# A change to a kernel

A Trainium2 kernel in Tile for eight cores. Each change is traced through the code before it is run; then its result is given, and at the end why.

## The inputs

From the reference program:

~~~python
kernel_name = 'mk_seq_postln_d1_jaxref_r4_790da4'
~~~

The reference program's inputs, by name, type and shape, before any split over the cores:

~~~text
L0_attn_x: bfloat16 [2, 2048, 256]
L0_attn_norm_w: bfloat16 [256]
L0_attn_norm_b: bfloat16 [256]
L0_attn_in_proj_w: bfloat16 [1024, 256]
L0_attn_conv_w: bfloat16 [512, 1, 4]
L0_attn_conv_b: bfloat16 [512]
L0_attn_x_proj_w: bfloat16 [33, 512]
L0_attn_dt_w: bfloat16 [512, 1]
L0_attn_dt_b: bfloat16 [512]
L0_attn_A_log: bfloat16 [512, 16]
L0_attn_D_skip: bfloat16 [512]
L0_attn_out_proj_w: bfloat16 [256, 512]
L0_ffn_router_w: bfloat16 [256, 8]
L0_ffn_router_b: bfloat16 [8]
L0_ffn_w1: bfloat16 [8, 256, 1024]
L0_ffn_b1: bfloat16 [8, 1024]
L0_ffn_w2: bfloat16 [8, 1024, 256]
L0_ffn_b2: bfloat16 [8, 256]
~~~

## The kernel

This version passes the check below.

~~~python
import numpy as np
import ml_dtypes
from concourse import mybir
import concourse.bass as bass
F = mybir.dt.float32
B = mybir.dt.bfloat16
A = mybir.ActivationFunctionType
O = mybir.AluOpType
ALL = [list(range(8))]
NP = 4
T = 128
CAP = 640
NE = 8
def input_shard_spec():
    return {}
def _consts():
    ident = np.eye(128, dtype=np.float32)
    tri = np.triu(np.ones((128, 128), np.float32))
    red = np.zeros((128, 256), np.float32)
    for dd in range(8):
        red[dd * 16:dd * 16 + 16, 120 + dd] = 1
    ind = np.zeros((128, 4, 128), np.float32)
    for q in range(4):
        ind[q, q, :] = 1
    ones = np.ones((128, 128), np.float32)
    one32 = np.zeros((128, 128), np.float32)
    one32[32] = 1
    c = np.concatenate([ident, 2 * ident, tri, ones, red, ind.reshape(128, -1), one32], 1)
    return c.astype(ml_dtypes.bfloat16)
def _percore():
    t = np.zeros((8, 128, 160), np.float32)
    for r in range(8):
        t[r, :, 0] = 1.0 if r > 0 else 0.0
        for q in range(r):
            t[r, q, 32:160] = 1.0
    return t.astype(ml_dtypes.bfloat16)
def kernel(tc, ins, outs):
    nc = tc.nc
    v, s, g, pe = nc.vector, nc.scalar, nc.gpsimd, nc.tensor
    I = {k[3:] if k.startswith("L0_") else k: a[tuple(slice(None) for _ in a.shape)] for k, a in ins.items()}
    pid = nc.sync.partition_id()
    cdram = nc.inline_tensor(_consts(), name="ctab")
    pdram = nc.inline_tensor(_percore(), name="ptab")
    from contextlib import ExitStack
    with ExitStack() as st:
        cp = st.enter_context(tc.sbuf_pool(name="const", bufs=1))
        wk = st.enter_context(tc.sbuf_pool(name="work", bufs=2))
        sc = st.enter_context(tc.sbuf_pool(name="scan", bufs=3))
        pc3 = st.enter_context(tc.sbuf_pool(name="piece", bufs=4))
        tp = st.enter_context(tc.sbuf_pool(name="tmp", bufs=1))
        ps_gen = st.enter_context(tc.psum_pool(name="psg", bufs=6))
        ps_y = st.enter_context(tc.psum_pool(name="psy", bufs=1))
        ps_o = st.enter_context(tc.psum_pool(name="pso", bufs=1))
        with tc.manual_schedule(engines={mybir.EngineType.Activation}):
            _body(tc, nc, I, outs, pid, cdram, pdram, cp, wk, sc, pc3, tp, ps_gen, ps_y, ps_o)
def _body(tc, nc, I, outs, pid, cdram, pdram, cp, wk, sc, pc3, tp, ps_gen, ps_y, ps_o):
    v, s, g, pe = nc.vector, nc.scalar, nc.gpsimd, nc.tensor
    def setE():
        s.preload_act_table_set("natural_log_exp_and_others")
    def setG():
        s.preload_act_table_set("gelu_and_others")
    setE()
    xf = I["attn_x"].flatten_outer_dims()
    xv = xf.rearrange("(p r t) d -> p r t d", p=NP, r=8)
    ct = cp.tile([128, 4 * 128 + 256 + 512 + 128], B, name="ct")
    ident, ident2, tri, ones = (ct[:, k * 128:(k + 1) * 128] for k in range(4))
    red = ct[:, 512:768]
    ind = ct[:, 768:1280].rearrange("p (q c) -> p q c", q=4)
    one32 = ct[:, 1280:1408]
    x_sb = cp.tile([128, NP, 256], B, name="x_sb")
    xh_sb = cp.tile([NP * 3, 256], B, name="xh_sb")
    vb = cp.tile([128, 16], B, name="vb")
    cw_b = cp.tile([128, 4, 4], B, name="cw_b")
    cbr = cp.tile([1, 512], B, name="cbr")
    dtr = cp.tile([1, 2, 512], B, name="dtr")
    al_b = cp.tile([128, 4, 2], B, name="al_b")
    pt = cp.tile([128, 160], B, name="pt")
    wi_n = wk.tile([128, 8, 256], B, name="wi_n", tag="oa", bufs=1)
    xw_n = wk.tile([33, 512], B, name="xw_n", tag="dl")
    wo_n = [wk.tile([128, 4, 128], B, name="wo_n", tag="hs", bufs=6) for _ in range(2)]
    wiv = I["attn_in_proj_w"].rearrange("(a p) d -> p a d", p=128)
    nc.scalar.dma_start(ct[:, :128], cdram[:, :128])
    nc.scalar.dma_start(wi_n[:, :4], wiv[:, :4])
    nc.sync.dma_start(x_sb[:, 0, :], xv[0, bass.ds(pid, 1), :, :].rearrange("o t d -> t (o d)"))
    nc.scalar.dma_start(vb[:, 0:2], I["attn_norm_w"].rearrange("(k p) -> p k", p=128))
    nc.scalar.dma_start(vb[:, 2:4], I["attn_norm_b"].rearrange("(k p) -> p k", p=128))
    nc.scalar.dma_start(cw_b[:], I["attn_conv_w"].rearrange("(a p) o k -> p a (o k)", p=128))
    prev = (pid + 7) % 8
    nc.sync.dma_start(xh_sb[0:3, :], xv[0, bass.ds(prev, 1), 125:128, :].rearrange("o t d -> (o t) d"))
    for p in range(1, NP):
        nc.sync.dma_start(xh_sb[3 * p:3 * p + 3, :], xf[bass.ds(pid * 128 + (p * 1024 - 3), 3), :])
    nc.sync.dma_start(x_sb[:, 1:, :], xv[1:, bass.ds(pid, 1), :, :].rearrange("p o t d -> t (p o) d"))
    nc.sync.dma_start(pt[:], pdram[bass.ds(pid, 1), :, :].rearrange("o p c -> p (o c)"))
    nc.scalar.dma_start(ct[:, 128:512], cdram[:, 128:512])
    nc.scalar.dma_start(wi_n[:, 4:], wiv[:, 4:])
    nc.scalar.dma_start(cbr[:], I["attn_conv_b"].rearrange("(o c) -> o c", o=1))
    nc.scalar.dma_start(xw_n[:], I["attn_x_proj_w"])
    g.dma_start(dtr[:, 0, :], I["attn_dt_w"].rearrange("c o -> o c"))
    g.dma_start(dtr[:, 1, :], I["attn_dt_b"].rearrange("(o c) -> o c", o=1))
    g.dma_start(vb[:, 4:8], I["attn_D_skip"].rearrange("(k p) -> p k", p=128))
    al = I["attn_A_log"].rearrange("(a s b d) n -> s (d n) a b", a=4, s=8, b=2)
    for b in range(2):
        nc.sync.dma_start(al_b[:, :, b], al[bass.ds(pid, 1), :, :, b].rearrange("o p a -> p (o a)"))
    g.dma_start(ct[:, 512:], cdram[:, 512:])
    for b in range(2):
        g.dma_start(wo_n[b][:], I["attn_out_proj_w"][b * 128:(b + 1) * 128, :].rearrange("p (a c) -> p a c", a=4))
    rw = cp.tile([128, 2, NE], B, name="rw")
    g.dma_start(rw[:], I["ffn_router_w"].rearrange("(k p) e -> p k e", p=128))
    rb = cp.tile([1, NE], B, name="rb")
    g.dma_start(rb[:], I["ffn_router_b"].rearrange("(o e) -> o e", o=1))
    bb = cp.tile([128, 2048], B, name="bb")
    g.memset(bb[:], 0.0)
    b1 = bb[:].rearrange("q (e h m) -> q e h m", e=NE, h=2)
    b2 = bb[:].rearrange("q (e d) -> q e d", e=NE)
    g.dma_start(b1[0:4], I["ffn_b1"].rearrange("e (h q m) -> q e h m", h=2, q=4))
    g.dma_start(b2[32:33], I["ffn_b2"].rearrange("(o e) d -> o e d", o=1))
    w1 = cp.tile([128, NE, 2, 1024], B, name="w1")
    w2 = cp.tile([128, NE, 8, 256], B, name="w2")
    pmask = pt[:, 0:1]
    ltsel = pt[:8, 32:160]
    def load_weights(c):
        e, w = 2 * (c % 4), c // 4
        if w == 0:
            nc.scalar.dma_start(w1[:, e:e + 2].rearrange("p e k h -> p (e k) h"),
                                I["ffn_w1"][e:e + 2].rearrange("e (k p) h -> p (e k) h", p=128))
        else:
            nc.scalar.dma_start(w2[:, e:e + 2].rearrange("p e q d -> p (e q) d"),
                                I["ffn_w2"][e:e + 2].rearrange("e (q p) d -> p (e q) d", p=128))
    for c in range(2):
        load_weights(c)
    eps = cp.tile([128, 1], F, name="eps")
    v.memset(eps[:], 1e-5)
    def tr_ps(shape):
        return ps_gen.tile(shape, B, name="g")
    def layer_stats(dst, src, P):
        st6 = wk.tile([P, 6], F, name="st6")
        v.bn_stats(st6[:], src)
        v.bn_aggr(dst, st6[:])
    mv = cp.tile([128, NP + 1, 2], F, name="mv")
    rs = cp.tile([128, NP + 1], F, name="rs")
    v.memset(mv[:], 1.0)
    layer_stats(mv[:, 0, :], x_sb[:, 0, :], 128)
    layer_stats(mv[:NP * 3, NP, :], xh_sb[:], NP * 3)
    s.activation(rs[:, 0:1], mv[:, 0, 1:2], A.Ln, bias=eps[:])
    s.activation(rs[:, 0:1], rs[:, 0:1], A.Exp, scale=-0.5)
    for p in range(1, NP):
        layer_stats(mv[:, p, :], x_sb[:, p, :], 128)
    s.activation(rs[:, 1:], mv[:, 1:, 1], A.Ln, bias=eps[:])
    s.activation(rs[:, 1:], rs[:, 1:], A.Exp, scale=-0.5)
    vf = cp.tile([128, 4], F, name="vf")
    v.tensor_copy(vf[:], vb[:, 0:4])
    nw, nb = vf[:, 0:2], vf[:, 2:4]
    xnh = cp.tile([NP * 3, 256], B, name="xnh")
    hT = cp.tile([128, 2, NP * 3], B, name="hT")
    def halo():
        v.tensor_scalar(xnh[:], xh_sb[:], mv[:NP * 3, NP, 0:1], rs[:NP * 3, NP:NP + 1], O.subtract, O.mult)
        ph = tr_ps([128, 2, 16])
        for k in range(2):
            pe.transpose(ph[:, k, :NP * 3], xnh[:, k * 128:(k + 1) * 128], ident[:NP * 3, :NP * 3])
        for k in range(2):
            v.tensor_scalar(hT[:, k, :], ph[:, k, :NP * 3], nw[:, k:k + 1], nb[:, k:k + 1], O.mult, O.add)
        for p in (0, 2):
            v.tensor_tensor(hT[:, :, 3 * p:3 * p + 3], hT[:, :, 3 * p:3 * p + 3], pmask[:, :, None].broadcast_to([128, 2, 3]), O.mult)
    PIECE = [dict() for _ in range(NP)]
    def preA(p):
        d = PIECE[p]
        xn = wk.tile([128, 256], B, name="xn")
        v.tensor_scalar(xn[:], x_sb[:, p, :], mv[:, p, 0:1], rs[:, p:p + 1], O.subtract, O.mult)
        pw = tr_ps([128, 2, 128])
        for k in range(2):
            pe.transpose(pw[:, k, :], xn[:, k * 128:(k + 1) * 128], ident)
        xT = wk.tile([128, 2, 131], B, name="xT")
        for k in range(2):
            s.activation(xT[:, k, 3:131], pw[:, k, :], A.Identity, bias=nb[:, k:k + 1], scale=nw[:, k:k + 1])
        yield
        v.tensor_copy(xT[:, :, 0:3], hT[:, :, 3 * p:3 * p + 3])
        xi = wk.tile([128, 4, 131], B, name="xi")
        for a2 in range(2):
            pi = ps_gen.tile([128, 2, 131], F, name="g")
            for b in range(2):
                a = 2 * a2 + b
                for k in range(2):
                    pe.matmul(pi[:, b], wiT[:, k, a * 128:(a + 1) * 128], xT[:, k], start=(b == 0 and k == 0), stop=(b == 1 and k == 1))
            s.activation(xi[:, 2 * a2:2 * a2 + 2], pi[:], A.Copy)
        yield
        pcv = ps_gen.tile([128, 4, 128], F, name="g")
        for a in range(4):
            for k in range(4):
                pe.matmul(pcv[:, a], diag[:, 4 * a + k, :], xi[:, a, k:k + 128], start=(a == 0 and k == 0), stop=False)
            pe.matmul(pcv[:, a], cbr[:, a * 128:(a + 1) * 128], ones[0:1, :], start=False, stop=a == 3)
        th = wk.tile([128, 4, 128], B, name="th")
        s.activation(th[:], pcv[:], A.Tanh)
        xc = wk.tile([128, 4, 128], B, name="xc")
        v.scalar_tensor_tensor(xc[:], th[:], 1.0, pcv[:], O.add, O.mult)
        yield
        pz = ps_gen.tile([128, 4, 128], F, name="g")
        for a in range(4):
            for k in range(2):
                pe.matmul(pz[:, a], wiT[:, k, 512 + a * 128:512 + (a + 1) * 128], xT[:, k, 3:131], start=(a == 0 and k == 0), stop=(a == 3 and k == 1))
        thz = wk.tile([128, 4, 128], B, name="thz", tag="th")
        s.activation(thz[:], pz[:], A.Tanh)
        sz = pc3.tile([128, 4, 128], B, name="sz")
        v.scalar_tensor_tensor(sz[:], thz[:], 1.0, pz[:], O.add, O.mult)
        yield
        px0 = ps_gen.tile([1, 128], F, name="g")
        for a in range(4):
            pe.matmul(px0[:], xwT[:, a, 0:1], xc[:, a], start=a == 0, stop=a == 3)
        xr = wk.tile([1, 128], B, name="xr")
        v.tensor_copy(xr[:], px0[:])
        bc = wk.tile([128, 2, 128], B, name="bc")
        pb = ps_gen.tile([128, 2, 128], F, name="g")
        for w in range(2):
            for a in range(4):
                pe.matmul(pb[:, w], wx[:, a, w, :], xc[:, a], start=(w == 0 and a == 0), stop=(w == 1 and a == 3))
        v.tensor_copy(bc[:], pb[:])
        d.update(xc=xc, xr=xr, bc=bc, sz=sz)
    early = [preA(0), preA(1)]
    setG()
    next(early[0])
    halo()
    next(early[1])
    wiT = cp.tile([128, 2, 1024], B, name="wiT")
    for hh in range(2):
        for k in range(2):
            pw = tr_ps([128, 4, 128])
            for a in range(4):
                pe.transpose(pw[:, a, :], wi_n[:, hh * 4 + a, k * 128:(k + 1) * 128], ident)
            v.tensor_scalar(wiT[:, k, hh * 512:(hh + 1) * 512], pw[:].rearrange("p a c -> p (a c)"), 1.0 if hh == 0 else 0.5, None, O.mult)
    v.tensor_scalar(cw_b[:], cw_b[:], 0.5, None, O.mult)
    diag = cp.tile([128, 16, 128], B, name="diag")
    v.tensor_tensor(diag[:], ident[:, None, :].broadcast_to([128, 16, 128]),
                    cw_b[:].rearrange("p a k -> p (a k)")[:, :, None].broadcast_to([128, 16, 128]), O.mult)
    v.tensor_scalar(cbr[:], cbr[:], 0.5, None, O.mult)
    xwT = cp.tile([128, 4, 33], B, name="xwT")
    px = tr_ps([128, 4, 64])
    for a in range(4):
        pe.transpose(px[:, a, :33], xw_n[:, a * 128:(a + 1) * 128], ident[:33, :33])
    v.tensor_copy(xwT[:], px[:, :, :33])
    wx = cp.tile([128, 4, 2, 128], B, name="wx")
    for q in range(2):
        for a in range(4):
            g.tensor_copy(wx[:, a, q, :].rearrange("p (d n) -> p d n", d=8),
                          xwT[:, a, None, 1 + 16 * q:17 + 16 * q].broadcast_to([128, 8, 16]))
    An = cp.tile([128, 8], F, name="An")
    woT = cp.tile([128, 4, 256], B, name="woT")
    def late_prep():
        s.activation(An[:], al_b[:].rearrange("p a b -> p (a b)"), A.Exp)
        v.tensor_scalar(An[:], An[:], -1.0, None, O.mult)
        for b in range(2):
            pw = tr_ps([128, 4, 128])
            for a in range(4):
                pe.transpose(pw[:, a, :], wo_n[b][:, a, :], ident)
            v.tensor_copy(woT[:, :, b * 128:(b + 1) * 128], pw[:])
    def preB(p):
        d = PIECE[p]
        xc, xr, bc = d["xc"], d["xr"], d["bc"]
        pv = ps_gen.tile([128, 4, 128], F, name="g")
        for a in range(4):
            pe.matmul(pv[:, a], dtr[:, 0, a * 128:(a + 1) * 128], xr[:], start=a == 0, stop=False)
            pe.matmul(pv[:, a], dtr[:, 1, a * 128:(a + 1) * 128], ones[0:1, :], start=False, stop=a == 3)
        ex = wk.tile([128, 4, 128], F, name="ex", bufs=1)
        s.activation(ex[:], pv[:], A.Abs)
        s.activation(ex[:], ex[:], A.Exp, scale=-1.0)
        s.activation(ex[:], ex[:], A.Ln, bias=1.0)
        dl = wk.tile([128, 4, 128], B, name="dl")
        v.scalar_tensor_tensor(dl[:], pv[:], 0.0, ex[:], O.max, O.add)
        dxs = wk.tile([128, 4, 128], B, name="dxs")
        v.tensor_tensor(dxs[:], dl[:], xc[:], O.mult)
        bca = pc3.tile([128, 8, 2, 128], B, name="bca", bufs=3)
        dla = pc3.tile([64, 8, 128], B, name="dla", bufs=2)
        dxa = pc3.tile([64, 8, 128], B, name="dxa", bufs=2)
        with tc.collective(replica_groups=ALL, shared_outs=[bca[:], dla[:], dxa[:]], sems=3) as cc:
            i0 = cc.remote_dma_broadcast_einops(bca[:].rearrange("p r q t -> p r (q t)"), bc[:].rearrange("p q t -> p (q t)"),
                                                remote_sem=cc.sems[0], repeat="R p f -> S p R f")
            pat = dict(rearrange="R (S j) a f -> S (a j) R f", sizes={"S": 8, "j": 16})
            i1 = cc.remote_dma_broadcast_einops(dla[:], dl[:], remote_sem=cc.sems[1], **pat)
            i2 = cc.remote_dma_broadcast_einops(dxa[:], dxs[:], remote_sem=cc.sems[2], **pat)
            cc.wait_inc(cc.sems[0], i0, acquire=[bca[:]])
            cc.wait_inc(cc.sems[1], i1, acquire=[dla[:]])
            cc.wait_inc(cc.sems[2], i2, acquire=[dxa[:]])
        xcD = pc3.tile([128, 4, 128], B, name="xcD")
        g.tensor_tensor(xcD[:], xc[:], vb[:, 4:8, None].broadcast_to([128, 4, 128]), O.mult)
        d.update(bca=bca, dla=dla, dxa=dxa, xcD=xcD)
    WL = [(0, 3), (0, 5), (0, 7), (1, 1), (1, 4), (1, 7)]
    def scanE(p):
        d = PIECE[p]
        d["da"], d["b"] = [], []
        for i in range(8):
            dx = sc.tile([128, 8, 128], B, name="dx")
            nc.sync.dma_start(dx[:].rearrange("p r t -> p (r t)"),
                              d["dxa"][8 * i:8 * i + 8].rearrange("p r t -> p (r t)")[:, None].broadcast_to([8, 16, 1024]))
            da = sc.tile([128, 1024], B, name="da", bufs=9)
            nc.sync.dma_start(da[:], d["dla"][8 * i:8 * i + 8].rearrange("p r t -> p (r t)")[:, None].broadcast_to([8, 16, 1024]))
            s.activation(da[:], da[:], A.Exp, scale=An[:, i:i + 1])
            if (p, i) in WL:
                load_weights(2 + WL.index((p, i)))
            b = sc.tile([128, 1024], B, name="b")
            eng = g if i % 8 != 7 else v
            eng.tensor_tensor(b[:].rearrange("p (r t) -> p r t", r=8), dx[:], d["bca"][:, :, 0, :], O.mult)
            d["da"].append(da)
            d["b"].append(b)
    hlast = [None] * 8
    def scanD(p):
        d = PIECE[p]
        py = ps_y.tile([128, 8, 64], F, name="py")
        for i in range(8):
            h_ = sc.tile([128, 1024], B, name="h", bufs=2)
            v.tensor_tensor_scan(h_[:], d["da"][i][:], d["b"][i][:], 0.0 if p % 2 == 0 else hlast[i], O.mult, O.add)
            if p % 2 == 0:
                hlast[i] = cp.tile([128, 1], F, name=f"hl{p}_{i}")[:]
                g.tensor_copy(hlast[i], h_[:, 1023:1024])
            hc = sc.tile([128, 8, 128], B, name="hc", bufs=2)
            v.tensor_tensor(hc[:], h_[:].rearrange("p (r t) -> p r t", r=8), d["bca"][:, :, 1, :], O.mult)
            for h in range(2):
                pe.matmul(py[:], red[:, 120 - 8 * i - 64 * h:248 - 8 * i - 64 * h], hc[:, :, 64 * h:64 * h + 64], start=(i == 0 and h == 0), stop=(i == 7 and h == 1))
        d["py"] = py
    cnts = []
    def post1(p):
        d = PIECE[p]
        ysb = wk.tile([128, 8, 64], B, name="ysb", bufs=1)
        v.tensor_copy(ysb[:], d["py"][:])
        ya = wk.tile([128, 8, 64], B, name="ya", bufs=1)
        with tc.collective(replica_groups=ALL, shared_outs=[ya[:]], sems=1) as cc:
            (r0,) = cc.sems
            inc = cc.remote_dma_broadcast_einops(
                ya[:], ysb[:], remote_sem=r0, rearrange="R (c j) S t -> S (R j) c t", sizes={"j": 16})
            cc.wait_inc(r0, inc, acquire=[ya[:]])
        gt = wk.tile([128, 4, 128], B, name="gt")
        for h in range(2):
            v.tensor_tensor(gt[:, :, 64 * h:64 * h + 64], ya[:, 4 * h:4 * h + 4, :], d["xcD"][:, :, 64 * h:64 * h + 64], O.add)
        v.tensor_tensor(gt[:], gt[:], d["sz"][:], O.mult)
        pa = ps_gen.tile([128, 256], F, name="g")
        for a in range(4):
            pe.matmul(pa[:], gt[:, a, :], woT[:, a, :], start=a == 0, stop=False)
        pe.matmul(pa[:], ident2, x_sb[:, p, :], start=False, stop=True)
        mvp = wk.tile([128, 2], F, name="mvp")
        layer_stats(mvp[:], pa[:], 128)
        r1 = wk.tile([128, 1], F, name="r1")
        s.activation(r1[:], mvp[:, 1:2], A.Ln, bias=eps[:])
        s.activation(r1[:], r1[:], A.Exp, scale=-0.5)
        x1 = wk.tile([128, 256], B, name="x1")
        v.tensor_scalar(x1[:], pa[:], mvp[:, 0:1], r1[:], O.subtract, O.mult)
        pw = tr_ps([128, 2, 128])
        for k in range(2):
            pe.transpose(pw[:, k, :], x1[:, k * 128:(k + 1) * 128], ident)
        x1T = wk.tile([128, 2, 128], B, name="x1T")
        v.tensor_copy(x1T[:], pw[:])
        pl_ = ps_gen.tile([128, NE], F, name="g")
        for k in range(2):
            pe.matmul(pl_[:], x1T[:, k, :], rw[:, k, :], start=k == 0, stop=False)
        pe.matmul(pl_[:], ones[0:1, :], rb[:], start=False, stop=True)
        lg = wk.tile([128, NE], F, name="lg")
        v.tensor_copy(lg[:], pl_[:])
        m8 = wk.tile([128, 8], F, name="m8")
        v.max(m8[:], lg[:])
        mk = wk.tile([128, NE], B, name="mk")
        v.tensor_scalar(mk[:], lg[:], m8[:, 1:2], None, O.is_ge)
        pcn = ps_gen.tile([1, NE], F, name="g")
        pe.matmul(pcn[:], ones[:, 0:1], mk[:], start=True, stop=True)
        cn = wk.tile([1, NE], B, name="cn")
        v.tensor_copy(cn[:], pcn[:])
        ca = cp.tile([8, NE], B, name=f"ca{p}")
        with tc.collective(replica_groups=ALL, shared_outs=[ca[:]], sems=1) as cc:
            (r0,) = cc.sems
            inc = cc.remote_dma_broadcast_einops(ca[:], cn[:], remote_sem=r0, repeat="R o e -> S (R o) e")
            cc.wait_inc(r0, inc, acquire=[ca[:]])
        cnts.append(ca)
        d.update(x1=x1, x1T=x1T, m8=m8, lg=lg, mk=mk, ca=ca)
    def post2(p):
        d = PIECE[p]
        m8, lg, mk, ca = d["m8"], d["lg"], d["mk"], d["ca"]
        nm = wk.tile([128, 1], F, name="nm")
        v.tensor_scalar(nm[:], m8[:, 0:1], -1.0, None, O.mult)
        sm = wk.tile([128, 1], F, name="sm")
        ge = wk.tile([128, NE], F, name="ge")
        s.activation(ge[:], lg[:], A.Exp, bias=nm[:], accum_out=sm[:])
        rc = wk.tile([128, 1], F, name="rc")
        v.reciprocal(rc[:], sm[:])
        gm = wk.tile([128, NE], F, name="gm")
        v.scalar_tensor_tensor(gm[:], ge[:], rc[:], mk[:], O.mult, O.mult)
        pp = ps_gen.tile([128, NE], F, name="g")
        pe.matmul(pp[:], tri, mk[:], start=True, stop=False)
        pe.matmul(pp[:], ltsel, ca[:], start=False, stop=p == 0)
        for q in range(p):
            pe.matmul(pp[:], ones[:8, :], cnts[q][:], start=False, stop=q == p - 1)
        w = wk.tile([128, NE], F, name="w")
        v.scalar_tensor_tensor(w[:], pp[:], CAP + 0.5, gm[:], O.is_lt, O.mult)
        d.update(w=w)
    def moeG(p):
        d = PIECE[p]
        d["hs"] = []
        for e in range(NE):
            for h in range(2):
                phh = ps_gen.tile([128, 4, 128], F, name="g")
                for q in range(4):
                    for k in range(2):
                        c = (h * 4 + q) * 128
                        pe.matmul(phh[:, q, :], w1[:, e, k, c:c + 128], d["x1T"][:, k, :], start=(q == 0 and k == 0), stop=False)
                pe.matmul(phh[:], b1[:, e, h, :], ind, start=False, stop=True)
                hs = wk.tile([128, 4, 128], B, name="hs", bufs=6)
                s.activation(hs[:], phh[:], A.Gelu)
                d["hs"].append(hs)
    def moeE(p):
        d = PIECE[p]
        acc = wk.tile([128, 256], F, name="acc")
        for e in range(NE):
            po = ps_o.tile([128, 256], F, name="po")
            for h in range(2):
                for q in range(4):
                    pe.matmul(po[:], d["hs"][2 * e + h][:, q, :], w2[:, e, h * 4 + q, :], start=(h == 0 and q == 0), stop=False)
            pe.matmul(po[:], one32, b2[:, e, :], start=False, stop=True)
            v.scalar_tensor_tensor(acc[:], po[:], d["w"][:, e:e + 1], d["x1"][:] if e == 0 else acc[:], O.mult, O.add)
        mv2 = wk.tile([128, 2], F, name="mv2")
        layer_stats(mv2[:], acc[:], 128)
        r2 = wk.tile([128, 1], F, name="r2")
        s.activation(r2[:], mv2[:, 1:2], A.Ln, bias=eps[:])
        s.activation(r2[:], r2[:], A.Exp, scale=-0.5)
        ot = wk.tile([128, 256], B, name="ot")
        v.tensor_scalar(ot[:], acc[:], mv2[:, 0:1], r2[:], O.subtract, O.mult)
        oa = wk.tile([128, 8, 256], B, name="oa", bufs=1)
        with tc.collective(replica_groups=ALL, shared_outs=[oa[:]], sems=1) as cc:
            (r0,) = cc.sems
            inc = cc.remote_dma_broadcast_einops(oa[:], ot[:], remote_sem=r0, repeat="R p f -> S p R f")
            cc.wait_inc(r0, inc, acquire=[oa[:]])
        of = outs[0][:, :, :].flatten_outer_dims().rearrange("(p r t) d -> p t r d", p=NP, r=8)
        nc.sync.dma_start(of[p], oa[:])
    def lock(*gens):
        gens = list(gens)
        while gens:
            gens = [q for q in gens if next(q, 0) is None]
    lock(*early)
    setE()
    preB(0)
    preB(1)
    late_prep()
    scanE(0)
    scanD(0)
    setG()
    lock(preA(2))
    setE()
    preB(2)
    scanE(1)
    for p in range(NP):
        post1(p)
        post2(p)
        if p + 1 < NP:
            scanD(p + 1)
        setG()
        if p == 0:
            lock(preA(3))
        moeG(p)
        setE()
        if p == 0:
            preB(3)
        if p + 2 < NP:
            scanE(p + 2)
        moeE(p)
~~~

## The check

Each version is built for the chip and then run in the instruction-level simulator with its race detector on. The run must end, and the outputs must be finite and agree with the reference within bounds. A version can fail by a data race, a semaphore race, a deadlock, NaN or inf, wrong values, a read of memory that it has not written, or a refusal by the build. The simulator fills memory that was never written with NaN and refuses most reads of bytes that still belong to an earlier tile. Tile gives a tile its slot at its first write; tiles of one tag take their slots in the order in which the code first writes them, while other ready work may be reordered; a deadlock over slots is found when the kernel is built.

## Change 1, to the kernel above

~~~diff
--- before.py
+++ after.py
@@ -76,8 +76,8 @@
     al_b = cp.tile([128, 4, 2], B, name="al_b")
     pt = cp.tile([128, 160], B, name="pt")
     wi_n = wk.tile([128, 8, 256], B, name="wi_n", tag="oa", bufs=1)
-    xw_n = wk.tile([33, 512], B, name="xw_n", tag="dl")
-    wo_n = [wk.tile([128, 4, 128], B, name="wo_n", tag="hs", bufs=6) for _ in range(2)]
+    xw_n = wk.tile([33, 512], B, name="xw_n", tag="k1", bufs=10)
+    wo_n = [wk.tile([128, 4, 128], B, name="wo_n", tag="k1", bufs=10) for _ in range(2)]
     wiv = I["attn_in_proj_w"].rearrange("(a p) d -> p a d", p=128)
     nc.scalar.dma_start(ct[:, :128], cdram[:, :128])
     nc.scalar.dma_start(wi_n[:, :4], wiv[:, :4])
@@ -115,7 +115,10 @@
     g.dma_start(b1[0:4], I["ffn_b1"].rearrange("e (h q m) -> q e h m", h=2, q=4))
     g.dma_start(b2[32:33], I["ffn_b2"].rearrange("(o e) d -> o e d", o=1))
     w1 = cp.tile([128, NE, 2, 1024], B, name="w1")
-    w2 = cp.tile([128, NE, 8, 256], B, name="w2")
+    pre_w = cp.tile([128, 4096], B, name="pre_w", tag="w2_3")
+    wiT = pre_w[:, :2048].rearrange("p (k c) -> p k c", k=2)
+    diag = pre_w[:, 2048:].rearrange("p (a c) -> p a c", a=16)
+    w2 = []
     pmask = pt[:, 0:1]
     ltsel = pt[:8, 32:160]
     def load_weights(c):
@@ -124,8 +127,9 @@
             nc.scalar.dma_start(w1[:, e:e + 2].rearrange("p e k h -> p (e k) h"),
                                 I["ffn_w1"][e:e + 2].rearrange("e (k p) h -> p (e k) h", p=128))
         else:
-            nc.scalar.dma_start(w2[:, e:e + 2].rearrange("p e q d -> p (e q) d"),
-                                I["ffn_w2"][e:e + 2].rearrange("e (q p) d -> p (e q) d", p=128))
+            t = cp.tile([128, 16, 256], B, name=f"w2_{e // 2}")
+            w2.append(t)
+            nc.scalar.dma_start(t[:], I["ffn_w2"][e:e + 2].rearrange("e (q p) d -> p (e q) d", p=128))
     for c in range(2):
         load_weights(c)
     eps = cp.tile([128, 1], F, name="eps")
@@ -188,16 +192,16 @@
             for k in range(4):
                 pe.matmul(pcv[:, a], diag[:, 4 * a + k, :], xi[:, a, k:k + 128], start=(a == 0 and k == 0), stop=False)
             pe.matmul(pcv[:, a], cbr[:, a * 128:(a + 1) * 128], ones[0:1, :], start=False, stop=a == 3)
-        th = wk.tile([128, 4, 128], B, name="th")
+        th = wk.tile([128, 4, 128], B, name="th", tag="k1", bufs=10)
         s.activation(th[:], pcv[:], A.Tanh)
-        xc = wk.tile([128, 4, 128], B, name="xc")
+        xc = wk.tile([128, 4, 128], B, name="xc", tag="k1", bufs=10)
         v.scalar_tensor_tensor(xc[:], th[:], 1.0, pcv[:], O.add, O.mult)
         yield
         pz = ps_gen.tile([128, 4, 128], F, name="g")
         for a in range(4):
             for k in range(2):
                 pe.matmul(pz[:, a], wiT[:, k, 512 + a * 128:512 + (a + 1) * 128], xT[:, k, 3:131], start=(a == 0 and k == 0), stop=(a == 3 and k == 1))
-        thz = wk.tile([128, 4, 128], B, name="thz", tag="th")
+        thz = wk.tile([128, 4, 128], B, name="thz", tag="k1", bufs=10)
         s.activation(thz[:], pz[:], A.Tanh)
         sz = pc3.tile([128, 4, 128], B, name="sz")
         v.scalar_tensor_tensor(sz[:], thz[:], 1.0, pz[:], O.add, O.mult)
@@ -214,12 +218,12 @@
                 pe.matmul(pb[:, w], wx[:, a, w, :], xc[:, a], start=(w == 0 and a == 0), stop=(w == 1 and a == 3))
         v.tensor_copy(bc[:], pb[:])
         d.update(xc=xc, xr=xr, bc=bc, sz=sz)
-    early = [preA(0), preA(1)]
+    early = [preA(q) for q in range(NP)]
     setG()
     next(early[0])
     halo()
-    next(early[1])
-    wiT = cp.tile([128, 2, 1024], B, name="wiT")
+    for q in early[1:]:
+        next(q)
     for hh in range(2):
         for k in range(2):
             pw = tr_ps([128, 4, 128])
@@ -227,8 +231,7 @@
                 pe.transpose(pw[:, a, :], wi_n[:, hh * 4 + a, k * 128:(k + 1) * 128], ident)
             v.tensor_scalar(wiT[:, k, hh * 512:(hh + 1) * 512], pw[:].rearrange("p a c -> p (a c)"), 1.0 if hh == 0 else 0.5, None, O.mult)
     v.tensor_scalar(cw_b[:], cw_b[:], 0.5, None, O.mult)
-    diag = cp.tile([128, 16, 128], B, name="diag")
-    v.tensor_tensor(diag[:], ident[:, None, :].broadcast_to([128, 16, 128]),
+    v.tensor_tensor(diag, ident[:, None, :].broadcast_to([128, 16, 128]),
                     cw_b[:].rearrange("p a k -> p (a k)")[:, :, None].broadcast_to([128, 16, 128]), O.mult)
     v.tensor_scalar(cbr[:], cbr[:], 0.5, None, O.mult)
     xwT = cp.tile([128, 4, 33], B, name="xwT")
@@ -262,13 +265,13 @@
         s.activation(ex[:], pv[:], A.Abs)
         s.activation(ex[:], ex[:], A.Exp, scale=-1.0)
         s.activation(ex[:], ex[:], A.Ln, bias=1.0)
-        dl = wk.tile([128, 4, 128], B, name="dl")
+        dl = wk.tile([128, 4, 128], B, name="dl", tag="k1", bufs=10)
         v.scalar_tensor_tensor(dl[:], pv[:], 0.0, ex[:], O.max, O.add)
-        dxs = wk.tile([128, 4, 128], B, name="dxs")
+        dxs = wk.tile([128, 4, 128], B, name="dxs", tag="k1", bufs=10)
         v.tensor_tensor(dxs[:], dl[:], xc[:], O.mult)
-        bca = pc3.tile([128, 8, 2, 128], B, name="bca", bufs=3)
-        dla = pc3.tile([64, 8, 128], B, name="dla", bufs=2)
-        dxa = pc3.tile([64, 8, 128], B, name="dxa", bufs=2)
+        bca = pc3.tile([128, 8, 2, 128], B, name="bca")
+        dla = pc3.tile([64, 8, 128], B, name="dla")
+        dxa = pc3.tile([64, 8, 128], B, name="dxa")
         with tc.collective(replica_groups=ALL, shared_outs=[bca[:], dla[:], dxa[:]], sems=3) as cc:
             i0 = cc.remote_dma_broadcast_einops(bca[:].rearrange("p r q t -> p r (q t)"), bc[:].rearrange("p q t -> p (q t)"),
                                                 remote_sem=cc.sems[0], repeat="R p f -> S p R f")
@@ -279,7 +282,7 @@
             cc.wait_inc(cc.sems[1], i1, acquire=[dla[:]])
             cc.wait_inc(cc.sems[2], i2, acquire=[dxa[:]])
         xcD = pc3.tile([128, 4, 128], B, name="xcD")
-        g.tensor_tensor(xcD[:], xc[:], vb[:, 4:8, None].broadcast_to([128, 4, 128]), O.mult)
+        v.tensor_tensor(xcD[:], xc[:], vb[:, 4:8, None].broadcast_to([128, 4, 128]), O.mult)
         d.update(bca=bca, dla=dla, dxa=dxa, xcD=xcD)
     WL = [(0, 3), (0, 5), (0, 7), (1, 1), (1, 4), (1, 7)]
     def scanE(p):
@@ -289,7 +292,7 @@
             dx = sc.tile([128, 8, 128], B, name="dx")
             nc.sync.dma_start(dx[:].rearrange("p r t -> p (r t)"),
                               d["dxa"][8 * i:8 * i + 8].rearrange("p r t -> p (r t)")[:, None].broadcast_to([8, 16, 1024]))
-            da = sc.tile([128, 1024], B, name="da", bufs=9)
+            da = sc.tile([128, 1024], B, name="da", bufs=8)
             nc.sync.dma_start(da[:], d["dla"][8 * i:8 * i + 8].rearrange("p r t -> p (r t)")[:, None].broadcast_to([8, 16, 1024]))
             s.activation(da[:], da[:], A.Exp, scale=An[:, i:i + 1])
             if (p, i) in WL:
@@ -325,7 +328,7 @@
             inc = cc.remote_dma_broadcast_einops(
                 ya[:], ysb[:], remote_sem=r0, rearrange="R (c j) S t -> S (R j) c t", sizes={"j": 16})
             cc.wait_inc(r0, inc, acquire=[ya[:]])
-        gt = wk.tile([128, 4, 128], B, name="gt")
+        gt = wk.tile([128, 4, 128], B, name="gt", bufs=1)
         for h in range(2):
             v.tensor_tensor(gt[:, :, 64 * h:64 * h + 64], ya[:, 4 * h:4 * h + 4, :], d["xcD"][:, :, 64 * h:64 * h + 64], O.add)
         v.tensor_tensor(gt[:], gt[:], d["sz"][:], O.mult)
@@ -397,17 +400,17 @@
                         c = (h * 4 + q) * 128
                         pe.matmul(phh[:, q, :], w1[:, e, k, c:c + 128], d["x1T"][:, k, :], start=(q == 0 and k == 0), stop=False)
                 pe.matmul(phh[:], b1[:, e, h, :], ind, start=False, stop=True)
-                hs = wk.tile([128, 4, 128], B, name="hs", bufs=6)
+                hs = wk.tile([128, 4, 128], B, name="hs", tag="k1", bufs=10)
                 s.activation(hs[:], phh[:], A.Gelu)
                 d["hs"].append(hs)
     def moeE(p):
         d = PIECE[p]
-        acc = wk.tile([128, 256], F, name="acc")
+        acc = wk.tile([128, 256], F, name="acc", bufs=1)
         for e in range(NE):
             po = ps_o.tile([128, 256], F, name="po")
             for h in range(2):
                 for q in range(4):
-                    pe.matmul(po[:], d["hs"][2 * e + h][:, q, :], w2[:, e, h * 4 + q, :], start=(h == 0 and q == 0), stop=False)
+                    pe.matmul(po[:], d["hs"][2 * e + h][:, q, :], w2[e // 2][:, (e % 2) * 8 + h * 4 + q, :], start=(h == 0 and q == 0), stop=False)
             pe.matmul(po[:], one32, b2[:, e, :], start=False, stop=True)
             v.scalar_tensor_tensor(acc[:], po[:], d["w"][:, e:e + 1], d["x1"][:] if e == 0 else acc[:], O.mult, O.add)
         mv2 = wk.tile([128, 2], F, name="mv2")
@@ -430,15 +433,11 @@
             gens = [q for q in gens if next(q, 0) is None]
     lock(*early)
     setE()
-    preB(0)
-    preB(1)
+    for p in range(NP):
+        preB(p)
     late_prep()
     scanE(0)
     scanD(0)
-    setG()
-    lock(preA(2))
-    setE()
-    preB(2)
     scanE(1)
     for p in range(NP):
         post1(p)
@@ -446,12 +445,8 @@
         if p + 1 < NP:
             scanD(p + 1)
         setG()
-        if p == 0:
-            lock(preA(3))
         moeG(p)
         setE()
-        if p == 0:
-            preB(3)
         if p + 2 < NP:
             scanE(p + 2)
         moeE(p)
~~~

### Trace

1. Hunks in order.
 - `xw_n`, `wo_n`: tags "dl"/"hs" become "k1", 10 slots.
 - `wiT`, `diag`: now views of `pre_w` (tag "w2_3", 8 KiB per partition); `w2` becomes a list of four 8 KiB tiles made in `load_weights`.
 - `th`, `xc`, `thz`: tag "k1".
 - `early`: four generators instead of two, all advanced one stage before `wiT` is filled.
 - `diag` is written as a view.
 - `dl`, `dxs`: tag "k1"; `bca`, `dla`, `dxa` take the pool's 4 slots; `xcD` moves from GpSimd to Vector.
 - `da`: 9 slots to 8; `gt`, `acc`: 2 to 1; `hs`: tag "k1"; `w2` is indexed by list.
 - Schedule: all four `preA`, then all four `preB`, then `late_prep` and the scans; the later `preA`/`preB` calls go.

2. Space. Added: `bca` 4 KiB, `dla` and `dxa` 4 KiB each, "k1" 10 KiB. Removed: `wiT` and `diag` 4 KiB each, "dl" 2, "th" 2, "xc" 2, "dxs" 2, "hs" 6, one `da` 2, one `gt` 1, one `acc` 1. `w2` stays at 32 KiB in total. The growth is 22 KiB and the saving 26 KiB, so the total falls.

3. Views over `pre_w`. `wiT` takes columns 0 to 2047 as [2, 1024] and `diag` columns 2048 to 4095 as [16, 128]; the halves are disjoint. Writers are the `v.tensor_scalar(wiT[...` and `v.tensor_tensor(diag, ...` lines, traced before stage 2 of any `preA`, which reads them. Does `w2_3` overwrite them early? It is created at c = 7, from `WL` entry (1, 7), in `scanE(1)`; it shares the single slot and must wait for the last readers, the `pz` and `pcv` matmuls of the four early pieces. All of these are traced earlier. No overlap.

4. `w2` indices. c = 4 to 7 gives e = 0, 2, 4, 6 and appends w2_0 to w2_3 in that order. A read of expert e uses `w2[e // 2]` at row `(e % 2) * 8 + h * 4 + q`, 0 to 15, matching the "(e q)" load. All appends occur by the end of `scanE(1)`, before the first `moeE`. Correct.

5. `xcD` on Vector: bf16 SBUF operands, partitions 0 to 127, so they start in one quadrant. Legal.

6. Four generators against two-slot tiles. `wk` has `bufs=2`, and the diff leaves `xT = wk.tile([128, 2, 131], B, name="xT")` alone. So tag "xT" has 2 slots for four pieces. The previous version had only `preA(0)` and `preA(1)` open together, which fits 2 exactly.
 Stage 1 by hand: `next(early[0])` writes xT(0) by `s.activation(xT[:, k, 3:131], pw[:, k, :], A.Identity, ...)`, taking one slot; `next(early[1])` takes the second. `next(early[2])` issues the same activation for xT(2), which needs the slot of xT(0) back. `next(early[3])` needs that of xT(1).

7. When is xT(0) released? Its readers are the halo columns' tile dependents, the stage 2 matmuls `pe.matmul(pi[:, b], wiT..., xT[:, k], ...)` and the stage 4 matmuls `pe.matmul(pz[:, a], ..., xT[:, k, 3:131], ...)`. The release therefore waits for pz(0).
 Can pz(0) run ahead of the stalled xT(2) activation? Its operands, xT(0) and `wiT`, come from Activation work before xT(2) and from PE and Vector. By operands alone PE could reorder it forward. But pz is `ps_gen.tile(..., name="g")`, and tiles of tag "g" are first written in code order. `lock(*early)` runs stage 2 of all pieces, then stage 3 of all, then stage 4. So the g order is pi(0) twice, pi(1) twice, pi(2) twice, pi(3) twice, pcv(0) to pcv(3), pz(0).

8. Two obstacles therefore stand before pz(0).
 First, pi(2) comes before pz(0) in g and its matmul reads xT(2), the very tile that is waiting. PE must first-write pi(2) before pz(0), pi(2) needs xT(2), xT(2) needs the slot of xT(0), and that needs pz(0).
 Second, pcv(0) reads xi(0), written by `s.activation(xi..., pi[:], A.Copy)`. Activation is under `tc.manual_schedule(engines={mybir.EngineType.Activation})`, so it keeps the written order, where xT(2) and xT(3) precede every xi.
 The first cycle needs nothing from the Activation order.

9. Could some free order break the cycle? The g order is fixed by first write. pi(2) cannot be first written without xT(2), since its first matmul (a = 0, k = 0) has xT(2) as its moving operand. xT(2) cannot be written without a slot, and both slots belong to xT(0) and xT(1); xT(1) is released by pz(1), still later in g. So no schedule frees either slot. PSUM count is not the cause: even unlimited g slots leave this ordering. At the stall pw(2) and pw(3) also hold two of the six g slots, unread.
 The question whether a third xT can ever be written is answered no.

10. Remaining two-slot tiles. `xn` is released by its transposes at once. `xr` and `bc`: xr(2) waits for pv(0) in `preB(0)`; at that point px0(2), pb(2), px0(3), pb(3) occupy 4 of 6 g slots and pv(0) can take a fifth, so xr(0) frees; bc(0) frees on its broadcast. `xi`: xi(2) would wait for pcv(0), which needs only xi(0) and pi(3) first written, with 4 of 8 pi slots already returned; that closes too.

11. "k1": `xw_n` 1, `wo_n` 2, then th and xc alternating, 8. That makes 11 against 10, and `xw_n` is freed after its transposes into `px`. With `wo_n` and four xc held, 4 remain for thz, then dl and dxs in turn. No cycle there. `late_prep` frees `wo_n` before any `hs`.

12. Weighing. Spaces, views, `w2` indices and operand legality hold. The xT tag has 2 slots while four pieces are open, and the slot of xT(0) is tied to pz(0), behind pi(2) in the g order, which needs xT(2). This cycle holds on every schedule and lies in the dependency graph, so it should be met when slots are allocated at build time, before any simulation. The forecast is a slot deadlock.

Verdict before the run: it deadlocks (chance of passing: 4 in 100).

### Result

The version deadlocked.

~~~text
concourse.bass_interp.DeadlockException: Deadlock detected!
Tile xT_230 (needed by I-314, InstTensorCopy from kernel.py::180) is waiting for a slot of tag 'xT' (without tag= or offset=, a tile's tag is its name) of pool 'work' (bufs=2); all of that tag's slots are held by xT_206, xT_222.
If the tiles on a line above must be live at the same time, raise bufs= for their tag or give some of them another tag.
Core 0, ins I-232, InstActivation from kernel.py::178 deadlocked waiting for instruction I-231, InstActivation from kernel.py::178 to start in instruction I-232
Core 0, ins I-239, InstActivation from kernel.py::178 deadlocked waiting for instruction I-232, InstActivation from kernel.py::178 to start in instruction I-239
Core 0, ins I-293, InstActivation from kernel.py::188 deadlocked waiting for instruction I-240, InstActivation from kernel.py::178 to start in instruction I-293
Core 0, ins I-299, InstActivation from kernel.py::188 deadlocked waiting for instruction I-293, InstActivation from kernel.py::188 to start in instruction I-299
Core 0, ins I-307, InstActivation from kernel.py::188 deadlocked waiting for instruction I-293, InstActivation from kernel.py::188 to start in instruction I-307
Core 0, ins I-313, InstActivation from kernel.py::188 deadlocked waiting for instruction I-307, InstA
~~~

## Trying a fix

Steps 6 to 9 found it: `xT_230`, needed by I-314 (the halo `tensor_copy`), is piece 2's tile; `xT_206` and `xT_222`, pieces 0 and 1, hold both slots. `early` opening four generators set it off; tag 'xT' needs four slots. The message is cut at "InstA".

~~~diff
--- before.py
+++ after.py
@@ -174,5 +174,5 @@
         for k in range(2):
             pe.transpose(pw[:, k, :], xn[:, k * 128:(k + 1) * 128], ident)
-        xT = wk.tile([128, 2, 131], B, name="xT")
+        xT = wk.tile([128, 2, 131], B, name="xT", bufs=4)
         for k in range(2):
             s.activation(xT[:, k, 3:131], pw[:, k, :], A.Identity, bias=nb[:, k:k + 1], scale=nw[:, k:k + 1])
~~~

Four slots let every xT be written before pz(0), so pi(2) and pi(3) can follow. Two more slots cost about 1.1 KiB per partition against the 4 KiB saved. The risk lies in tags xi, xr and bc, still at two: pcv(0), pcv(1), pv(0) and pv(1) find "g" slots five and six, so these should drain, if Vector and PE reorder freely. Deeper collectives are a smaller risk. Chance of passing: 77 in 100.

The patched version passed the check.

The run confirms that four xT slots remove the deadlock, and that xi, xr and bc pass with two slots each; the patched version was not run on a chip. The patch cures the fault and keeps all four pieces open. It gives up two more xT slots, 1048 bytes per partition before padding, which the forecast's "about 1.1 KiB" rounds up. Opening the pieces two at a time in `early` would be another place to mend it.

## Why change 1 failed

The rule comes from the check's text and the message: a tile needs a free slot of its tag at its first write, so a tag must have a slot for each tile that must be live at the same time. Here xT(2) and xT(3) must be written, for `pi(2)` and `pi(3)`, before `pz(0)` can release xT(0), which makes four. A tile that only lives into a later stage does not by itself need a slot per piece: `xi` does so too, but `pcv(0)` can release xi(0) before xi(2) is written. In the first kernel only `preA(0)` and `preA(1)` were open together, and `preA(2)` and `preA(3)` each ran alone, so two xT slots were enough.

On a chip. The build stops while the instructions are being ordered, so no program exists and nothing reaches a chip.

The trace in hindsight. The forecast was right, for the right cause. Steps 6 to 9 decided it. The message confirms the slot wait and prints step 8's second obstacle, the Activation order; the printed part does not show the `pi`/tag-g order.

Step 7, "Its readers are the halo columns' tile dependents", is false: `v.tensor_copy(xT[:, :, 0:3], ...)` writes xT; its readers are the `pi` and `pz` matmuls. Step 10, "needs only xi(0) and pi(3) first written", is false: `pcv` also reads `diag`, `cbr` and `ones`, which adds no cycle. The same sentence's "4 of 8 pi slots" is false as a count of slots: there are eight `pi` tiles, and they share the six slots of tag g. Step 3, "stage 2 of any `preA`, which reads them", is false for `diag`: stage 2 reads only `wiT`, and `diag` is read by the `pcv` matmuls of stage 3; both writers still come earlier in the code.

Step 2 recounts to 22 KiB grown and 26 saved. Step 10's conclusion that `xi`, `xr` and `bc` do not deadlock at two slots is borne out: the patched version leaves all three at two and passes.

To carry over. When a change opens more generator pieces in lockstep, compare each tile's `bufs` with the number of pieces whose tile is live at once. Then check whether the releasing read stands behind a stage that needs the missing slot.
